# A change to a kernel

A Trainium2 kernel in raw Bass for eight cores. Each change is traced through the code before it is run; then its result is given, and at the end why.

## The inputs

From the reference program:

~~~python
kernel_name = 'mk_adj_resnorm_d1_adj_r2_81babd'
_drawn_inputs = setup_inputs
def setup_inputs(seed: int=0):
    np.random.seed(seed)
    _w = jnp.asarray
    def _rec_inputs():
        import jax
        import jax.numpy as jnp
        _gk = jax.random.key(seed)
        x = -0.000929 + 1 * jax.random.normal(jax.random.fold_in(_gk, 1), (2048, 256), jnp.float32)
        _w = (1.0 + jnp.arange(2048, dtype=jnp.float32)) ** (-0.5)
        _w = _w / _w.mean()
        _pij = jnp.clip(0.0078125 * _w[:, None] * _w[None, :], 0.0, 1.0)
        _a = jax.random.uniform(jax.random.fold_in(_gk, 2), (2048, 2048)) < _pij
        _af = _a.astype(jnp.float32)
        _af = _af * jax.random.uniform(jax.random.fold_in(_gk, 3), (2048, 2048), jnp.float32, 0.05, 5.22011)
        adj = _af
        return (x, adj)
    x, adj = _rec_inputs()
    def _L0_gnn_setup():
        import jax, jax.numpy as jnp
        import numpy as np
        N = 1024
        HID = 256
        H = 8
        key = jax.random.key(seed)
        ks = jax.random.split(key, 8)
        x = jax.random.normal(ks[0], (N, HID), dtype=jnp.float32)
        sp = jax.random.normal(ks[1], (N, N), dtype=jnp.float32)
        zero_mask = jax.random.uniform(ks[2], (N, N)) < 0.2
        spatial_encoding = jnp.where(zero_mask, 0.0, sp)
        edge_encoding = jax.random.normal(ks[3], (N, N), dtype=jnp.float32)
        s = 1.0 / np.sqrt(HID)
        Wq = jax.random.normal(ks[4], (HID, HID * H), dtype=jnp.float32) * s
        Wk = jax.random.normal(ks[5], (HID, HID * H), dtype=jnp.float32) * s
        Wv = jax.random.normal(ks[6], (HID, HID * H), dtype=jnp.float32) * s
        Wout = jax.random.normal(ks[7], (HID * H, HID), dtype=jnp.float32) * (1.0 / np.sqrt(HID * H))
        return {'x': x, 'spatial_encoding': spatial_encoding, 'edge_encoding': edge_encoding, 'Wq': Wq, 'Wk': Wk, 'Wv': Wv, 'Wout': Wout}
    _L0_gnn_all = _L0_gnn_setup()
    _L0_gnn_in = {k: v for k, v in _L0_gnn_all.items() if k in ('Wq', 'Wk', 'Wv', 'Wout')}
    del _L0_gnn_all
    return {'x': x, 'adj': adj, 'L0_gnn_Wq': _L0_gnn_in['Wq'], 'L0_gnn_Wk': _L0_gnn_in['Wk'], 'L0_gnn_Wv': _L0_gnn_in['Wv'], 'L0_gnn_Wout': _L0_gnn_in['Wout']}
def setup_inputs(seed=0):
    import zlib
    import numpy as np
    out = dict(_drawn_inputs(seed))
    spreads = {}
    factors = {}
    for name, (base, spread) in spreads.items():
        noise = np.random.default_rng([zlib.crc32(name.encode()), seed]).standard_normal(out[name].shape)
        drawn = base * np.exp(spread * noise) if base else spread * noise
        out[name] = jnp.asarray(drawn.astype(out[name].dtype))
    for name, factor in factors.items():
        out[name] = (out[name] * factor).astype(out[name].dtype)
    return out
~~~

## The kernel

This version passes the check below. Parts that the changes do not touch are left out, as marked.

~~~python
from contextlib import ExitStack
import concourse.bass as bass
from concourse import mybir
F32 = mybir.dt.float32
F32R = mybir.dt.float32r
ALU = mybir.AluOpType
ACT = mybir.ActivationFunctionType
AX = mybir.AxisListType
CORES = 8
P = 128
BANK = 512
MASKED = -1000000.0
EPS = 1e-5
def build_program(n, d, H):
    nc = bass.Bass("TRN2", target_bir_lowering=False, dynamic_dma_scratch_size=8192)
    R = n // H
    T = d // P
    ST = R // P
    CP = H // 2
    PAIRS = H // 2
    ITEMS = PAIRS * CP
    WIDE = ST * 2 * R
    HALF_SCALE = 0.5 * float(d) ** -0.5
    assert T == 2 and ST == 2 and 2 * R == BANK and 2 * d == BANK and H == CORES and CP == 4
# ... lines 25 to 29 left out
    wout = dram("wout", [H, P, T, d])
    x_t = dram("x_t", [PAIRS, P, T * 2 * R])
    x_n = dram("x_n", [PAIRS, P, 2 * ST * d])
    adj_t = dram("adj_t", [CP, P, ST * 2 * R])
# ... lines 34 to 36 left out
    def sb(name, shape, dt=F32):
        return ctx.enter_context(nc.sbuf_tensor(name, shape, dt))
    def sem(name):
        return ctx.enter_context(nc.semaphore(name))
    LOGITS = 10
    m_hi, m_lo = sb("m_hi", [P, CP, T, BANK], F32R), sb("m_lo", [P, CP, T, BANK], F32R)
    wv_hi, wv_lo = sb("wv_hi", [P, CP, T, BANK], F32R), sb("wv_lo", [P, CP, T, BANK], F32R)
    bias = sb("bias", [P, CP, WIDE])
    qk_hi, qk_lo = sb("qk_hi", [P, 2, 2, 2, R], F32R), sb("qk_lo", [P, 2, 2, 2, R], F32R)
    z_hi, z_lo = sb("z_hi", [P, 2, 2, 2, R], F32R), sb("z_lo", [P, 2, 2, 2, R], F32R)
    logits = [sb(f"logits{u}", [P, WIDE]) for u in range(LOGITS)]
    p_hi = [sb(f"p_hi{h}", [P, ST, BANK], F32R) for h in range(2)]
    p_lo = [sb(f"p_lo{h}", [P, ST, BANK], F32R) for h in range(2)]
    xa_hi, xa_lo = sb("xa_hi", [P, WIDE], F32R), sb("xa_lo", [P, WIDE], F32R)
    xb_hi, xb_lo = sb("xb_hi", [P, WIDE], F32R), sb("xb_lo", [P, WIDE], F32R)
# ... lines 52 to 62 stand in the diff
    eps, std, rstd = sb("eps", [P, 1]), sb("std", [P, ST]), sb("rstd", [P, ST])
    table_warm = sb("table_warm", [P, 2])
    wq_raw, wq_hi, wq_lo = wo_raw, wo_hi, wo_lo
    wk_raw = [raw[:, :].rearrange("p (k t e) -> p k t e", k=2, t=T) for raw in logits[LOGITS - CP:]]
# ... lines 67 to 73 stand in the diff
    wq_in, wk_in = [sem(f"wq_in{e}") for e in range(T)], [sem(f"wk_in{piece}") for piece in range(CP + 2)]
    adj_in, wv_in = [sem(f"adj_in{c}") for c in range(CP)], [sem(f"wv_in{c}") for c in range(CP)]
    xt_in, xn_in, wo_in, res_in = sem("xt_in"), sem("xn_in"), sem("wo_in"), sem("res_in")
    const_steps = sem("const_steps")
    wq_hi_ready, wq_lo_ready = sem("wq_hi_ready"), sem("wq_lo_ready")
    wk_hi_ready, wk_lo_ready = sem("wk_hi_ready"), sem("wk_lo_ready")
    filled, evicted = sem("filled"), sem("evicted")
    mk_hi_ready, q_hi_ready, z_hi_ready = sem("mk_hi_ready"), sem("q_hi_ready"), sem("z_hi_ready")
    wv_hi_ready, wv_lo_ready = sem("wv_hi_ready"), sem("wv_lo_ready")
    xt_hi_ready, xt_lo_ready = sem("xt_hi_ready"), sem("xt_lo_ready")
    xn_hi_ready, xn_lo_ready = sem("xn_hi_ready"), sem("xn_lo_ready")
    wo_hi_ready, wo_lo_ready = sem("wo_hi_ready"), sem("wo_lo_ready")
    mask_ready, bias_ready, masks_joined = sem("mask_ready"), sem("bias_ready"), sem("masks_joined")
    keep_ps, keep_ready = sem("keep_ps"), sem("keep_ready")
    max_steps = [sem(f"max_steps{h}") for h in range(2)]
    keymax_ps, rowmax_ready, maxes_ps, maxes_ready = (
        sem("keymax_ps"), sem("rowmax_ready"), sem("maxes_ps"), sem("maxes_ready"))
    shifted, last_shifted, exp_ready = sem("shifted"), sem("last_shifted"), sem("exp_ready")
# ... lines 92 to 99 stand in the diff
    stored = sem("stored")
    Z_LAG, O_LAG = CP, CP + 1
    LAST = PAIRS - 1
    BY_DVE = ITEMS - CP
    BY_POOL_TILES = 2 * BY_DVE
# ... lines 105 to 108 left out
    def fill_numbers():
# ... lines 110 to 114 left out
        for g in range(CP + 2, ITEMS - 1):
            order += [("q", g, 0), ("q", g, 1), ("s", g, 0), ("s", g, 1), ("z", g - Z_LAG, 0), ("z", g - Z_LAG, 1)]
        g = ITEMS - 1
        order += [("q", g, 0), ("q", g, 1), ("s", g, 0), ("z", g - Z_LAG, 0), ("z", g - Z_LAG, 1), ("s", g, 1)]
        for i in range(BY_DVE, ITEMS):
            order += [("z", i, 0), ("z", i, 1)]
        return {name: at for at, name in enumerate(order)}
# ... lines 122 to 136 left out
    def in_qk_home(i):
        return i in (ITEMS - 3, ITEMS - 1)
# ... lines 139 to 154 left out
    def tile_no(i, h):
        return 2 * i + h
    def logits_of(i, h):
        return logits[tile_no(i, h) % LOGITS]
    def sums_after(i):
        p, c = divmod(i, CP)
        return p * (2 * CP - 1) + 2 * c + 1
    def maxes_after(i):
        p, c = divmod(i, CP)
# ... lines 164 to 169 stand in the diff
        def load_xt(p):
            sp.dma_start(staging[:, :], x_t[p]).then_inc(xt_in, 16)
        def load_xn(p):
            sp.dma_start(staging[:, :], x_n[p]).then_inc(xn_in, 16)
# ... lines 174 to 185 left out
        def load_adj(c):
            sp.dma_start(bias[:, c, :], adj_t[c]).then_inc(adj_in[c], 16)
# ... lines 188 to 205 left out
        for p in range(1, PAIRS):
# ... lines 207 to 214 left out
            else:
                load_xn(p)
                for h in range(2 * p - 2, H):
# ... lines 218 to 223 left out
    def _(pe):
# ... lines 225 to 227 left out
        def warm_up():
            pe.wait_ge(const_steps, 2)
# ... lines 230 to 234 left out
        def stage_m(c):
            f = fill("m", c)
            claim(f, 1)
            for blocks in (slice(0, 1), slice(1, 2)) if c == 0 else (slice(0, 2),):
# ... lines 239 to 255 left out
                for e in range(T):
                    pe.wait_ge(wk_lo_ready, landed(e))
                    for t in range(T):
                        done = product(t, 0, 1, e, start=False, stop=e == T - 1)
            done.then_inc(filled, 1)
# ... lines 261 to 274 left out
        def stage_q_low(i, k):
# ... lines 276 to 278 left out
            for t in halves_of(f):
                for e in range(T):
                    done = pe.matmul(half_of(f, t), m_hi[:, c, e, k * d + t * P:k * d + (t + 1) * P],
                                     xt_cut(p, 1)[:, e, :], start=False, stop=e == T - 1)
            done.then_inc(filled, 1)
# ... lines 284 to 300 left out
        def stage_s_low(i, h):
            pe.wait_ge(evicted, fill("q", i, 1) + 1)
            for s in halves_of(fill("s", i, h)):
                for e in range(T):
                    done = s_product(i, h, s, 0, 1, e, start=False, stop=e == T - 1)
            done.then_inc(filled, 1)
# ... lines 307 to 312 left out
        def stage_z_high(i, h):
# ... lines 314 to 317 left out
            pe.wait_ge(p_hi_ready, tile_no(i, h) + 1)
            for at, t in enumerate(halves_of(f)):
                if at:
# ... lines 321 to 324 left out
        def stage_z_low(i, h):
            pe.wait_ge(p_lo_ready, tile_no(i, h) + 1)
            for t in halves_of(fill("z", i, h)):
                for s in range(ST):
                    done = z_product(i, h, t, 0, 1, s, start=False, stop=s == ST - 1)
            done.then_inc(filled, 1)
# ... lines 331 to 337 left out
        def stage_o_high(i, k):
# ... lines 339 to 341 left out
            elif c == k == 0:
                pe.wait_ge(y_added, 2 * ST * p)
# ... lines 344 to 348 left out
        def stage_o_low(i, k):
            c = i % CP
            pe.wait_ge(evicted, fill("z", i, 1) + 1)
            for t in range(T):
                for e in range(T):
                    done = o_product(i, k, t, 0, 1, e, start=False, stop=c == CP - 1 and k == 1 and e == T - 1)
            done.then_inc(o_ps, 1)
# ... lines 356 to 358 left out
        def stage_last_o(t):
            i = ITEMS - 1
# ... lines 361 to 366 left out
            for k in range(2):
                for e in range(T):
                    done = o_product(i, k, t, 0, 1, e, start=False, stop=k == 1 and e == T - 1)
            done.then_inc(o_ps, 1)
        def transpose_keymax(p, h):
            pe.wait_ge(max_steps[h], (p + 1) * STEPS)
            if h:
# ... lines 374 to 383 stand in the diff
                done = pe.transpose(ps_m[:, h * R + s * P:h * R + (s + 1) * P], keymax[h][:, s * P:(s + 1) * P],
                                    ident[:, :])
            done.then_inc(keymax_ps, 1)
        def spread_maxes(p, h):
            pe.wait_ge(rowmax_ready, 2 * p + h + 1)
            for s in range(ST):
                done = pe.transpose(ps_m[:, h * R + s * P:h * R + (s + 1) * P],
                                    rowmax[:, h, s:s + 1].to_broadcast([P, P]), ident[:, :])
# ... lines 392 to 411 stand in the diff
                             skip_group_check=True, **kw)
        def stage_y(p, h):
            pe.wait_ge(o_lo_ready, p + 1)
            pe.wait_ge(wo_lo_ready, 2 * p + h + 1)
            for s in range(ST):
                for e in range(T):
                    for a, b in ((0, 0), (0, 1), (1, 0)):
                        done = y_product(p, h, ps_o[:, h, s * d:(s + 1) * d], s, e, a, b,
                                         start=s == e == a == b == 0, stop=e == T - 1 and a == 1)
            done.then_inc(y_ps, 1)
        def last_y_product(s, h, e, a, b, **kw):
            return y_product(LAST, h, y_last(s, h), s, e, a, b, **kw)
        def stage_last_y():
# ... lines 425 to 445 stand in the diff
        stage_q(0, 0)
        stage_m(2)
        stage_q(0, 1)
# ... lines 449 to 473 left out
        for g in range(CP + 2, ITEMS - 1):
# ... lines 475 to 479 left out
            if c == 0:
                sum_probs(p - 2)
# ... lines 482 to 496 left out
        g, i = ITEMS - 1, BY_DVE - 1
        stage_q(g, 0)
        stage_o(i - 1, 0)
# ... lines 500 to 505 stand in the diff
        stage_z_low(i, 1)
        stage_s_high(g, 1)
        spread_maxes(LAST, 0)
        stage_s_low(g, 1)
        stage_o(i, 0)
        stage_o(i, 1)
        transpose_keymax(LAST, 1)
# ... lines 513 to 519 stand in the diff
        for i in range(BY_DVE + 1, ITEMS):
            for j in range(2):
                stage_z(i, j)
                stage_o(i - 1, j)
        stage_last_o(0)
        sum_probs(LAST)
# ... lines 526 to 528 left out
    def _(act):
        def cut_wq(e):
            act.wait_ge(wq_in[e], 16)
            act.activation(wq_hi[:, e, :], wq_raw[:, e, :], ACT.Copy).then_inc(wq_hi_ready, 1)
        def cut_wk(piece):
# ... lines 534 to 537 left out
            act.activation(wk_hi[c % 2][:, blocks, es], wk_raw[c][:, blocks, es], ACT.Copy).then_inc(wk_hi_ready, 1)
        def cut_m(c):
            act.wait_ge(filled, fill("m", c) + 1)
            for half, banks in parts_of(fill("m", c)):
                done = act.activation(m_hi[:, c, half, :], ps[:, banks, :], ACT.Copy, scale=HALF_SCALE)
            done.then_inc(mk_hi_ready, 1)
        def cut_wv(c):
            act.wait_ge(wv_in[c], 16)
            act.activation(wv_hi[:, c, :, :].rearrange("p t e -> p (t e)"), wv_raw[c][:, :],
                           ACT.Copy).then_inc(wv_hi_ready, 1)
        def cut_xt(p):
# ... lines 549 to 551 left out
            act.activation(xt_of(p)[0][:, :], staging[:, :], ACT.Copy).then_inc(xt_hi_ready, 1)
        def cut_xn(p):
# ... lines 554 to 558 left out
            act.activation(xa_hi[:, :], staging[:, :], ACT.Copy).then_inc(xn_hi_ready, 1)
        def cut_wo(p, h):
# ... lines 561 to 563 left out
            elif h == 0:
                act.wait_ge(y_ps, 2 * p - 1)
            elif p == LAST:
                act.wait_ge(o_ps, 2 * (ITEMS - 1))
            else:
                act.wait_ge(o_ps, 2 * CP * (p + 1))
                if p == LAST - 1:
                    act.wait_ge(filled, fill("s", ITEMS - 1, 1) + 1)
            act.activation(wo_cut(p, h, 0), wo_raw[:, :, :], ACT.Copy).then_inc(wo_hi_ready, 1)
        def cut_q(i, k):
            f = fill("q", i, k)
            act.wait_ge(filled, f + 1)
            if i >= 2:
                before = {2: 0, 3: 1, 4: 2, 5: 4}.get(i, i - 1)
                act.wait_ge(filled, fill("s", before, 1) + 1)
            for half, banks in parts_of(f):
                done = act.activation(qk_of(i)[0][:, :, half, k, :].rearrange("p h t r -> p t h r"),
                                      ps[:, banks, :].rearrange("p t (h r) -> p t h r", h=2), ACT.Copy)
            done.then_inc(q_hi_ready, 1)
        def copy_maxes(p, h):
            act.wait_ge(maxes_ps, 2 * p + h + 1)
# ... lines 585 to 590 stand in the diff
            else:
                act.wait_ge(last_shifted, tile_no(i, h) - BY_POOL_TILES + 1)
            act.activation(logits_of(i, h)[:, :], logits_of(i, h)[:, :], ACT.Exp, scale=2.0).then_inc(exp_ready, 1)
        def cut_p(i, h):
            act.wait_ge(exp_ready, tile_no(i, h) + 1)
            if i:
                act.wait_ge(filled, fill("z", i - 1, h) + 1)
            act.activation(p_hi[h][:, :, :].rearrange("p s e -> p (s e)"), logits_of(i, h)[:, :],
                           ACT.Copy).then_inc(p_hi_ready, 1)
        def cut_z(i, h):
            f = fill("z", i, h)
            act.wait_ge(filled, f + 1)
            if i > BY_DVE + 1:
                act.wait_ge(o_ps, 2 * (i - 1))
            elif 0 < i <= BY_DVE:
                act.wait_ge(o_ps, 2 * i)
            for half, banks in parts_of(f):
                done = act.activation(z_of(i)[0][:, half, :, h, :],
                                      ps[:, banks, :].rearrange("p t (k r) -> p t k r", k=2), ACT.Copy)
            done.then_inc(z_hi_ready, 1)
        def cut_o(p):
            act.wait_ge(o_ps, 2 * CP * (p + 1))
            if p == LAST - 1:
                act.wait_ge(filled, fill("s", ITEMS - 1, 1) + 1)
            act.activation(o_cut(p, 0).rearrange("p t h r -> p t (h r)"), ps_o[:, :, :],
                           ACT.Copy).then_inc(o_hi_ready, 1)
        def cut_last_o(t):
            act.wait_ge(o_ps, 2 * (ITEMS - 1) + t + 1)
            act.activation(o_cut(LAST, 0)[:, t, :, :].rearrange("p h r -> p (h r)"), ps_o[:, t, :],
                           ACT.Copy).then_inc(o_hi_ready, 1)
        for e in range(T):
# ... lines 622 to 627 stand in the diff
        cut_wq(1)
        cut_wk(2)
        cut_wk(3)
# ... lines 631 to 634 left out
        cut_q(0, 0)
        cut_wk(5)
        cut_m(2)
        cut_q(0, 1)
        cut_m(3)
        cut_wo(0, 0)
        for r in range(1, CP + 1):
            cut_q(r, 0)
            if r == 1:
                cut_xt(1)
            elif r < CP:
                cut_wv(2 * (r - 2))
            cut_q(r, 1)
            if 1 < r < CP:
                cut_wv(2 * (r - 2) + 1)
        copy_maxes(0, 0)
        cut_xn(0)
        exps(0, 0)
        cut_p(0, 0)
        copy_maxes(0, 1)
        cut_q(CP + 1, 0)
        exps(0, 1)
        cut_p(0, 1)
        cut_q(CP + 1, 1)
        cut_z(0, 0)
        cut_z(0, 1)
        exps(1, 0)
        cut_p(1, 0)
        exps(1, 1)
        cut_p(1, 1)
        cut_z(1, 0)
        for g in range(CP + 2, ITEMS - 1):
            p, c = divmod(g, CP)
            i = g - Z_LAG
            if c == 0:
                copy_maxes(p - 1, 0)
            cut_z(i - 1, 1)
            if c == 0:
                cut_q(g, 0)
                copy_maxes(p - 1, 1)
                exps(i, 0)
                cut_p(i, 0)
                cut_xn(p - 1)
                exps(i, 1)
                cut_p(i, 1)
                cut_q(g, 1)
                cut_o(p - 2)
                cut_wo(p - 2, 1)
            else:
# ... lines 684 to 686 left out
                cut_p(i, 0)
                cut_q(g, 0)
                exps(i, 1)
                cut_p(i, 1)
# ... lines 691 to 696 stand in the diff
        exps(i, 0)
        cut_p(i, 0)
        cut_q(g, 0)
# ... lines 700 to 717 stand in the diff
            cut_z(i - 1, 1)
            exps(i, 1)
            cut_p(i, 1)
            if i == BY_DVE + 1:
                cut_wo(LAST, 0)
            cut_z(i, 0)
# ... lines 724 to 734 stand in the diff
            pool.wait_ge(xt_hi_ready, p + 1)
            if p > 1:
                pool.wait_ge(max_steps[1], maxes_after(p * CP - 1))
            pool.tensor_tensor(xt_of(p)[1][:, :], staging[:, :], xt_of(p)[0][:, :],
                               ALU.subtract).then_inc(xt_lo_ready, 1)
        def cut_xn(p):
            pool.wait_ge(xn_hi_ready, p + 1)
            pool.tensor_tensor(xa_lo[:, :], staging[:, :], xa_hi[:, :], ALU.subtract).then_inc(xn_lo_ready, 1)
        def cut_wo(p, h):
            pool.wait_ge(wo_hi_ready, 2 * p + h + 1)
            pool.tensor_tensor(wo_cut(p, h, 1), wo_raw[:, :, :], wo_cut(p, h, 0),
                               ALU.subtract).then_inc(wo_lo_ready, 1)
        def cut_wv(c):
# ... lines 748 to 751 left out
            pool.tensor_tensor(wv_lo[:, c, :, :].rearrange("p t e -> p (t e)"), wv_raw[c][:, :],
                               wv_hi[:, c, :, :].rearrange("p t e -> p (t e)"),
                               ALU.subtract).then_inc(wv_lo_ready, 1)
        def make_mask(c):
            pool.wait_ge(adj_in[c], 16)
            pool.tensor_scalar(masks[c], bias[:, c, :], 0.0, None, ALU.is_equal).then_inc(mask_ready, 1)
# ... lines 758 to 772 stand in the diff
            pool.tensor_tensor(tile, tile, maxes[h][:, :].unsqueeze(1).to_broadcast([P, WIDE // R, R]),
                               ALU.subtract).then_inc(shifted, 1)
# ... lines 775 to 786 stand in the diff
                pool.tensor_tensor(total[:, :], total[:, :], prob[:, 0:BANK], ALU.add).then_inc(summed[h], 1)
                pool.wait_ge(summed[h], sums_after(i) - 1)
                pool.tensor_tensor(total[:, :], total[:, :], prob[:, BANK:WIDE], ALU.add).then_inc(summed[h], 1)
        pool.memset(ident[:, :], 0.0).then_inc(const_steps, 1)
        pool.wait_ge(const_steps, 1)
        pool.affine_select(out=ident[:, :], in_=ident[:, :], compare_op=ALU.not_equal, fill=1.0, base=0,
                           pattern=[[-1, P]], channel_multiplier=1).then_inc(const_steps, 1)
        pool.memset(eps[:, :], EPS)
        pool.memset(ones[:, :], 1.0).then_inc(const_steps, 1)
# ... lines 796 to 800 left out
        for c in range(CP):
            join_masks(c)
        for c in range(CP):
# ... lines 804 to 814 stand in the diff
            p, c = divmod(g, CP)
            i = g - Z_LAG
            shift(i, 0)
            shift(i, 1)
            if c == 1 and p > 1:
                cut_wo(p - 1, 0)
            sum_probs(i, 0)
            if c == 0:
                cut_xn(p - 1)
            sum_probs(i, 1)
            if c == 0:
                cut_wo(p - 2, 1)
# ... lines 827 to 837 stand in the diff
    @block.vector
    def _(dve):
        def cut_wq(e):
            dve.wait_ge(wq_hi_ready, e + 1)
            dve.tensor_tensor(wq_lo[:, e, :], wq_raw[:, e, :], wq_hi[:, e, :], ALU.subtract).then_inc(wq_lo_ready, 1)
        def cut_wk(piece):
            c, blocks, es = wk_pieces[piece]
            dve.wait_ge(wk_hi_ready, piece + 1)
            dve.tensor_tensor(wk_lo[c % 2][:, blocks, es], wk_raw[c][:, blocks, es], wk_hi[c % 2][:, blocks, es],
                              ALU.subtract).then_inc(wk_lo_ready, 1)
        def cut_m(c):
            dve.wait_ge(mk_hi_ready, c + 1)
            for half, banks in parts_of(fill("m", c)):
                done = dve.scalar_tensor_tensor(m_lo[:, c, half, :], ps[:, banks, :], HALF_SCALE, m_hi[:, c, half, :],
                                                ALU.mult, ALU.subtract)
            done.then_inc(evicted, 1)
        def make_bias(c):
            dve.wait_ge(mask_ready, c + 1)
            dve.scalar_tensor_tensor(bias[:, c, :], masks[c], 0.5 * MASKED, bias[:, c, :],
                                     ALU.mult, ALU.add).then_inc(bias_ready, 1)
        def make_keep():
            dve.wait_ge(keep_ps, 1)
            dve.tensor_scalar(keep[:, :], ps_m[:, 0:2 * ST].rearrange("p (s o) -> p s o", o=2)[:, :, 0],
                              2 * P - 0.5, None, ALU.is_lt).then_inc(keep_ready, 1)
        def cut_q(i, k):
            dve.wait_ge(q_hi_ready, 2 * i + k + 1)
            for half, banks in parts_of(fill("q", i, k)):
                hi, lo = (cut[:, :, half, k, :].rearrange("p h t r -> p t h r") for cut in qk_of(i))
                done = dve.tensor_tensor(lo, ps[:, banks, :].rearrange("p t (h r) -> p t h r", h=2), hi, ALU.subtract)
            done.then_inc(evicted, 1)
        def add_bias(i, h):
# ... lines 869 to 872 left out
            old = tile_no(i, h) - LOGITS
            if old >= 0:
                dve.wait_ge(summed[h], sums_after(old // 2))
                dve.wait_ge(p_lo_ready, old + 1)
            elif old >= -CP:
                dve.wait_ge(wv_lo_ready, old + CP + 1)
            new, offset = (raw.rearrange("p (s q) -> p s q", s=ST) for raw in (logits_of(i, h)[:, :], bias[:, c, :]))
            for half, banks in parts_of(f):
                done = dve.tensor_tensor(new[:, half, :], ps[:, banks, :], offset[:, half, :], ALU.add)
            done.then_inc(evicted, 1)
        def join_maxes(i, h):
            p, c = divmod(i, CP)
            new, key = logits_of(i, h), keymax[h]
            dve.wait_ge(evicted, fill("s", i, h) + 1)
            if c == 0:
                if p:
                    dve.wait_ge(keymax_ps, 2 * (p - 1) + h + 1)
                dve.tensor_tensor(key[:, :], new[:, 0:BANK], new[:, BANK:WIDE], ALU.max).then_inc(max_steps[h], 1)
            else:
                for s in range(ST):
                    dve.wait_ge(max_steps[h], p * STEPS + 2 * c - 1 + s)
                    dve.tensor_tensor(key[:, :], key[:, :], new[:, s * BANK:(s + 1) * BANK],
                                      ALU.max).then_inc(max_steps[h], 1)
            if c == CP - 1:
                dve.wait_ge(max_steps[h], (p + 1) * STEPS - 1)
                dve.tensor_tensor(key[:, 0:R], key[:, 0:R], key[:, R:BANK], ALU.max).then_inc(max_steps[h], 1)
        def reduce_maxes(p, h):
            dve.wait_ge(keymax_ps, 2 * p + h + 1)
            if h:
# ... lines 902 to 911 stand in the diff
            dve.tensor_tensor(p_lo[h][:, :, :].rearrange("p s e -> p (s e)"), logits_of(i, h)[:, :],
                              p_hi[h][:, :, :].rearrange("p s e -> p (s e)"),
                              ALU.subtract).then_inc(p_lo_ready, 1)
        def cut_z(i, h):
            dve.wait_ge(z_hi_ready, 2 * i + h + 1)
            for half, banks in parts_of(fill("z", i, h)):
                hi, lo = (cut[:, half, :, h, :] for cut in z_of(i))
                done = dve.tensor_tensor(lo, ps[:, banks, :].rearrange("p t (k r) -> p t k r", k=2), hi, ALU.subtract)
            done.then_inc(evicted, 1)
        def cut_o(p):
            dve.wait_ge(o_hi_ready, p + 1)
            hi, lo = (o_cut(p, part).rearrange("p t h r -> p t (h r)") for part in range(2))
            dve.tensor_tensor(lo, ps_o[:, :, :], hi, ALU.subtract).then_inc(o_lo_ready, 1)
        def cut_last_o(t):
            dve.wait_ge(o_hi_ready, LAST + t + 1)
            hi, lo = (o_cut(LAST, part)[:, t, :, :].rearrange("p h r -> p (h r)") for part in range(2))
            dve.tensor_tensor(lo, ps_o[:, t, :], hi, ALU.subtract).then_inc(o_lo_ready, 1)
        def sum_probs(i, h):
            total, prob = p_sum[h], logits_of(i, h)
            dve.wait_ge(exp_ready, tile_no(i, h) + 1)
            dve.wait_ge(summed[h], sums_after(i - 1))
            dve.tensor_tensor(total[:, :], total[:, :], prob[:, 0:BANK], ALU.add).then_inc(summed[h], 1)
            dve.wait_ge(summed[h], sums_after(i) - 1)
            dve.tensor_tensor(total[:, :], total[:, :], prob[:, BANK:WIDE], ALU.add).then_inc(summed[h], 1)
        def join_sums(p):
            for h in range(2):
# ... lines 938 to 943 stand in the diff
                dve.wait_ge(weight_ready, p)
            dve.reciprocal(rdenom[:, :, :].rearrange("p h s -> p (h s)"),
                           ps_m[:, 0:4 * ST].rearrange("p (s o) -> p s o", o=2)[:, :, 0]).then_inc(rdenom_ready, 1)
        def make_weights(p):
            dve.wait_ge(rdenom_ready, p + 1)
            if p:
                dve.wait_ge(y_added, 2 * ST * p)
            dve.tensor_tensor(weight[:, :, :], rdenom[:, :, :], keep[:, :].unsqueeze(1).to_broadcast([P, 2, ST]),
                              ALU.mult).then_inc(weight_ready, 1)
        def add_head(p, h):
            for s in range(ST):
                if p == h == 0:
                    dve.wait_ge(res_in, 16)
                else:
                    dve.wait_ge(y_added, ST * (2 * p + h - 1) + s + 1)
                dve.wait_ge(y_ps, 2 * p + h + 1)
                dve.wait_ge(weight_ready, p + 1)
# ... lines 961 to 986 stand in the diff
        cut_wk(0)
        cut_wq(1)
        cut_wk(1)
# ... lines 990 to 994 left out
        cut_q(0, 0)
# ... lines 996 to 998 left out
        cut_q(0, 1)
        make_bias(1)
        cut_m(3)
        for r in range(1, CP + 1):
            cut_q(r, 0)
# ... lines 1004 to 1009 left out
            cut_q(r, 1)
# ... lines 1011 to 1013 left out
            join_maxes(r - 1, 1)
            if r == 1:
                make_bias(3)
# ... lines 1017 to 1026 stand in the diff
        cut_p(1, 0)
        join_maxes(CP, 1)
        cut_p(1, 1)
        add_bias(CP + 1, 0)
# ... lines 1031 to 1033 left out
        cut_z(1, 0)
        for g in range(CP + 2, ITEMS - 1):
            p, c = divmod(g, CP)
            i = g - Z_LAG
# ... lines 1038 to 1043 stand in the diff
                make_weights(p - 2)
            cut_q(g, 1)
            cut_p(i, 0)
            if c == 0:
                cut_o(p - 2)
            cut_p(i, 1)
            if c == CP - 1:
                join_sums(p - 1)
# ... lines 1052 to 1056 left out
            else:
                add_bias(g, 1)
                add_head(p - 2, 0)
                join_maxes(g, 0)
                add_head(p - 2, 1)
                join_maxes(g, 1)
            if c == CP - 1:
                reduce_maxes(p, 0)
            cut_z(i, 0)
# ... lines 1066 to 1105 stand in the diff
        cut_last_o(1)
        normalise()
    ctx.close()
    return nc
def kernel(x, adj, L0_gnn_Wq, L0_gnn_Wk, L0_gnn_Wv, L0_gnn_Wout):
# ... lines 1111 to 1114 left out
    H = wq.shape[1] // d
    R, T, CP, ST, PAIRS = n // H, d // P, H // 2, n // H // P, H // 2
    lay = np.ascontiguousarray
    shared = {
        "wk_t": lay(wk.reshape(d, CP, 2, T, P).transpose(1, 4, 2, 3, 0)),
        "wv": lay(wv.reshape(T, P, CP, 2 * d).transpose(2, 1, 0, 3).reshape(CP, P, T * 2 * d)),
        "wout": lay(wout.reshape(H, T, P, d).transpose(0, 2, 1, 3)),
        "x_t": lay(x.reshape(PAIRS, 2, R, T, P).transpose(0, 4, 3, 1, 2).reshape(PAIRS, P, T * 2 * R)),
# ... lines 1123 to 1125 left out
    for b in range(CORES):
        rows = adj[b::H]
        in_maps.append(dict(
            shared,
            wq_t=lay(wq[:, b * d:(b + 1) * d].reshape(d, T, P).transpose(2, 1, 0)),
            adj_t=lay(rows.reshape(R, ST, P, CP, 2).transpose(3, 2, 1, 4, 0).reshape(CP, P, ST * 2 * R)),
            x_res=lay(x[b::H].reshape(ST, P, d).transpose(1, 0, 2)),
        ))
    nc = build_program(n, d, H)
    r = run_bass_kernel_spmd(nc, in_maps, core_ids=list(range(CORES)))
    outs = [r.results[b]["out"].transpose(1, 0, 2).reshape(R, d) for b in range(CORES)]
    return lay(np.stack(outs, axis=1).reshape(n, d))
~~~

## The check

Each version is built for the chip and then run in the instruction-level simulator with its race detector on. The run must end, and the outputs must be finite and agree with the reference within bounds. A version can fail by a data race, a semaphore race, a deadlock, NaN or inf, wrong values, a read of memory that it has not written, or a refusal by the build. The simulator fills memory that was never written with NaN and refuses most reads of bytes that still belong to an earlier tile.

## Change 1, to the kernel above

~~~diff
--- before.py
+++ after.py
@@ -52,11 +52,11 @@
     staging, wo_raw = sb("staging", [P, WIDE]), sb("wo_raw", [P, T, d])
     wo_hi, wo_lo = sb("wo_hi", [P, T, d], F32R), sb("wo_lo", [P, T, d], F32R)
     acc = sb("acc", [P, ST, d])
-    den_hi, den_lo = sb("den_hi", [P, 2, R], F32R), sb("den_lo", [P, 2, R], F32R)
     keymax = [sb(f"keymax{h}", [P, BANK]) for h in range(2)]
     maxes = [sb(f"maxes{h}", [P, R]) for h in range(2)]
     rowmax = sb("rowmax", [P, 2, ST])
     p_sum = [sb(f"p_sum{h}", [P, BANK]) for h in range(2)]
+    den_hi, den_lo, ones_r = sb("den_hi", [P, 2, R], F32R), sb("den_lo", [P, 2, R], F32R), sb("ones_r", [P, 2], F32R)
     ident, ones = sb("ident", [P, P]), sb("ones", [P, 2])
     keep, rdenom, weight = sb("keep", [P, ST]), sb("rdenom", [P, 2, ST]), sb("weight", [P, 2, ST])
     stats, moments = sb("stats", [P, ST, 6]), sb("moments", [P, ST, 2])
@@ -67,7 +67,7 @@
     wv_raw = logits[LOGITS - CP:]
     wk_hi, wk_lo = ([cut[:, :, :].rearrange("p k (t e) -> p k t e", t=T) for cut in cuts] for cuts in (p_hi, p_lo))
     masks = [wv_lo[:, c, :, :].rearrange("p t e -> p (t e)") for c in range(CP)]
-    all_masked = p_sum[1]
+    all_masked = den_hi[:, :, :].rearrange("p h r -> p (h r)")
     ps = ctx.enter_context(nc.psum_tensor("ps_ring", [P, 5, BANK], F32))
     ps_m = ctx.enter_context(nc.psum_tensor("ps_misc", [P, BANK], F32))
     ps_o = ctx.enter_context(nc.psum_tensor("ps_o", [P, 2, BANK], F32))
@@ -92,8 +92,9 @@
     summed = [sem(f"summed{h}") for h in range(2)]
     p_hi_ready, p_lo_ready = sem("p_hi_ready"), sem("p_lo_ready")
     o_ps, o_hi_ready, o_lo_ready = sem("o_ps"), sem("o_hi_ready"), sem("o_lo_ready")
-    sums_joined, denom_ps, rdenom_ready, weight_ready = (
-        sem("sums_joined"), sem("denom_ps"), sem("rdenom_ready"), sem("weight_ready"))
+    sums_joined, den_hi_ready, den_lo_ready = sem("sums_joined"), sem("den_hi_ready"), sem("den_lo_ready")
+    ones_ready, denom_ps, rdenom_ready, weight_ready = (
+        sem("ones_ready"), sem("denom_ps"), sem("rdenom_ready"), sem("weight_ready"))
     y_ps, y_added = sem("y_ps"), sem("y_added")
     stats_ready, moments_ready, std_ready, rstd_ready, normed = (
         sem("stats_ready"), sem("moments_ready"), sem("std_ready"), sem("rstd_ready"), sem("normed"))
@@ -164,6 +165,8 @@
         return p * STEPS + 2 * c + (2 if c == CP - 1 else 1)
     def y_last(s, h):
         return ps[:, 2 * s + h, 0:d]
+    def last_y_no(s, h):
+        return 2 * LAST + 2 * s + h
     block = ctx.enter_context(nc.Block())
     @block.sync
     def _(sp):
@@ -374,10 +377,12 @@
                 pe.wait_ge(rowmax_ready, 2 * p + 1)
                 if p == 0:
                     pe.wait_ge(maxes_ready, 1)
+                elif p == LAST:
+                    pe.wait_ge(last_shifted, 1)
             elif p:
                 pe.wait_ge(maxes_ready, 2 * p)
                 if p > 1:
-                    pe.wait_ge(rdenom_ready, p - 1)
+                    pe.wait_ge(rdenom_ready, p if p == LAST else p - 1)
             else:
                 pe.wait_ge(keep_ready, 1)
             for s in range(ST):
@@ -392,20 +397,23 @@
             done.then_inc(maxes_ps, 1)
         def count_masked():
             pe.wait_ge(masks_joined, 2 * CP - 1)
-            pe.wait_ge(const_steps, 3)
+            pe.wait_ge(ones_ready, 1)
             for s in range(ST):
                 for k in range(2):
                     done = pe.matmul(ps_m[:, 2 * s:2 * s + 2], all_masked[:, k * R + s * P:k * R + (s + 1) * P],
-                                     ones[:, :], start=k == 0, stop=k == 1)
+                                     ones_r[:, :], start=k == 0, stop=k == 1)
             done.then_inc(keep_ps, 1)
         def sum_probs(p):
-            pe.wait_ge(sums_joined, 2 * (p + 1))
-            pe.wait_ge(maxes_ready, min(2 * p + 4, H))
+            pe.wait_ge(den_lo_ready, p + 1)
+            pe.wait_ge(maxes_ready, min(2 * p + 4, H - 2))
+            if p == LAST:
+                pe.wait_ge(last_shifted, 2 * CP)
             for h in range(2):
                 for s in range(ST):
                     at = 2 * (ST * h + s)
-                    done = pe.matmul(ps_m[:, at:at + 2], p_sum[h][:, s * P:(s + 1) * P], ones[:, :],
-                                     start=True, stop=True)
+                    for den in (den_hi, den_lo):
+                        done = pe.matmul(ps_m[:, at:at + 2], den[:, h, s * P:(s + 1) * P], ones_r[:, :],
+                                         start=den is den_hi, stop=den is den_lo)
             done.then_inc(denom_ps, 1)
         def y_product(p, h, y, s, e, a, b, **kw):
             return pe.matmul(y, o_cut(p, a)[:, e, h, s * P:(s + 1) * P], wo_cut(p, h, b)[:, e, :],
@@ -425,21 +433,25 @@
             pe.wait_ge(wo_lo_ready, H)
             pe.wait_ge(evicted, fill("z", ITEMS - 1, 1) + 1)
             pe.wait_ge(o_hi_ready, LAST + 1)
-            for h in range(2):
-                for s in range(ST):
+            for s in range(ST):
+                for h in range(2):
                     for b in range(2):
                         last_y_product(s, h, 0, 0, b, start=b == 0, stop=False)
             pe.wait_ge(o_lo_ready, LAST + 1)
-            for h in range(2):
-                for s in range(ST):
+            for s in range(ST):
+                for h in range(2):
                     last_y_product(s, h, 0, 1, 0, start=False, stop=False)
             pe.wait_ge(o_hi_ready, LAST + 2)
             for h in range(2):
-                for s in range(ST):
-                    for b in range(2):
-                        last_y_product(s, h, 1, 0, b, start=False, stop=False)
-                    pe.wait_ge(o_lo_ready, LAST + 2)
-                    last_y_product(s, h, 1, 1, 0, start=False, stop=True).then_inc(y_ps, 1)
+                for b in range(2):
+                    last_y_product(0, h, 1, 0, b, start=False, stop=False)
+            pe.wait_ge(o_lo_ready, LAST + 2)
+            for h in range(2):
+                last_y_product(0, h, 1, 1, 0, start=False, stop=True).then_inc(y_ps, 1)
+            for h in range(2):
+                for b in range(2):
+                    last_y_product(1, h, 1, 0, b, start=False, stop=False)
+                last_y_product(1, h, 1, 1, 0, start=False, stop=True).then_inc(y_ps, 1)
         warm_up()
         stage_m(0)
         stage_m(1)
@@ -500,6 +512,7 @@
         stage_q(g, 1)
         stage_o(i - 1, 1)
         stage_s(g, 0)
+        sum_probs(LAST - 1)
         stage_z(i, 0)
         stage_z_high(i, 1)
         transpose_keymax(LAST, 0)
@@ -513,7 +526,6 @@
         stage_z_high(BY_DVE, 0)
         spread_maxes(LAST, 1)
         stage_z_low(BY_DVE, 0)
-        sum_probs(LAST - 1)
         stage_y(LAST - 1, 0)
         stage_y(LAST - 1, 1)
         stage_z(BY_DVE, 1)
@@ -585,6 +597,15 @@
             if p:
                 act.wait_ge(shifted, tile_no(p * CP - 1, h) + 1)
             act.activation(maxes[h][:, :], ps_m[:, h * R:(h + 1) * R], ACT.Copy).then_inc(maxes_ready, 1)
+        def cut_sums(p):
+            act.wait_ge(sums_joined, 2 * (p + 1))
+            if p:
+                act.wait_ge(denom_ps, p)
+            else:
+                act.wait_ge(keep_ps, 1)
+            for h in range(2):
+                done = act.activation(den_hi[:, h, :], p_sum[h][:, 0:R], ACT.Copy)
+            done.then_inc(den_hi_ready, 1)
         def exps(i, h):
             if tile_no(i, h) < BY_POOL_TILES:
                 act.wait_ge(shifted, tile_no(i, h) + 1)
@@ -622,6 +643,7 @@
             act.dma_start(wq_raw[:, e, :], wq_t[:, e, :]).then_inc(wq_in[e], 16)
         act.wait_ge(const_steps, 3)
         act.activation(table_warm[:, :], ones[:, :], ACT.Exp)
+        act.activation(ones_r[:, :], ones[:, :], ACT.Copy).then_inc(ones_ready, 1)
         cut_wk(0)
         cut_wq(0)
         cut_wk(1)
@@ -691,6 +713,7 @@
                 cut_q(g, 1)
             if c == CP - 1:
                 cut_xt(p + 1)
+                cut_sums(p - 1)
             cut_z(i, 0)
         g, i = ITEMS - 1, BY_DVE - 1
         cut_z(i - 1, 1)
@@ -700,18 +723,17 @@
         exps(i, 1)
         cut_p(i, 1)
         cut_q(g, 1)
+        cut_sums(LAST - 1)
         cut_z(i, 0)
         cut_xn(LAST)
         cut_z(i, 1)
-        copy_maxes(LAST, 0)
         exps(BY_DVE, 0)
         cut_p(BY_DVE, 0)
         cut_o(LAST - 1)
         cut_wo(LAST - 1, 1)
-        copy_maxes(LAST, 1)
-        cut_z(BY_DVE, 0)
         exps(BY_DVE, 1)
         cut_p(BY_DVE, 1)
+        cut_z(BY_DVE, 0)
         for i in range(BY_DVE + 1, ITEMS):
             exps(i, 0)
             cut_p(i, 0)
@@ -724,11 +746,13 @@
         act.wait_ge(const_steps, 3)
         act.activation(table_warm[:, :], ones[:, :], ACT.Sqrt)
         cut_z(ITEMS - 1, 1)
+        cut_sums(LAST)
         cut_wo(LAST, 1)
         for t in range(T):
             cut_last_o(t)
-        act.wait_ge(moments_ready, ST)
-        act.activation(std[:, :], moments[:, :, 1], ACT.Sqrt, bias=eps[:, :]).then_inc(std_ready, 1)
+        for s in range(ST):
+            act.wait_ge(moments_ready, s + 1)
+            act.activation(std[:, s:s + 1], moments[:, s, 1:2], ACT.Sqrt, bias=eps[:, :]).then_inc(std_ready, 1)
     @block.gpsimd
     def _(pool):
         def cut_xt(p):
@@ -758,15 +782,17 @@
         def join_masks(c):
             pool.wait_ge(mask_ready, c + 1)
             if c == 0:
-                pool.tensor_tensor(all_masked[:, :], masks[c][:, 0:BANK], masks[c][:, BANK:WIDE],
+                pool.tensor_tensor(all_masked, masks[c][:, 0:BANK], masks[c][:, BANK:WIDE],
                                    ALU.mult).then_inc(masks_joined, 1)
             else:
                 for s in range(ST):
                     pool.wait_ge(masks_joined, 2 * c - 1 + s)
-                    pool.tensor_tensor(all_masked[:, :], all_masked[:, :], masks[c][:, s * BANK:(s + 1) * BANK],
+                    pool.tensor_tensor(all_masked, all_masked, masks[c][:, s * BANK:(s + 1) * BANK],
                                        ALU.mult).then_inc(masks_joined, 1)
         def shift(i, h):
             pool.wait_ge(maxes_ready, 2 * (i // CP) + h + 1)
+            if i == 1:
+                pool.wait_ge(shifted, 2)
             if h == 0 and i > 1 and i % CP:
                 pool.wait_ge(max_steps[1], maxes_after(i + Z_LAG - 1))
             tile = logits_of(i, h)[:, :].rearrange("p (k q) -> p k q", q=R)
@@ -775,12 +801,12 @@
         def sum_probs(i, h):
             p, c = divmod(i, CP)
             total, prob = p_sum[h], logits_of(i, h)
+            if i >= BY_DVE:
+                pool.wait_ge(p_lo_ready, tile_no(i, h) + 1)
             pool.wait_ge(exp_ready, tile_no(i, h) + 1)
             if c == 0:
                 if p:
-                    pool.wait_ge(denom_ps, p)
-                else:
-                    pool.wait_ge(keep_ps, 1)
+                    pool.wait_ge(den_lo_ready, p)
                 pool.tensor_tensor(total[:, :], prob[:, 0:BANK], prob[:, BANK:WIDE], ALU.add).then_inc(summed[h], 1)
             else:
                 pool.wait_ge(summed[h], sums_after(i - 1))
@@ -804,11 +830,12 @@
             cut_wv(c)
         shift(0, 0)
         cut_xn(0)
-        shift(0, 1)
+        pool.wait_ge(shifted, 2)
         sum_probs(0, 0)
-        sum_probs(0, 1)
+        pool.wait_ge(p_lo_ready, 2)
         shift(1, 0)
         shift(1, 1)
+        sum_probs(0, 1)
         sum_probs(1, 0)
         sum_probs(1, 1)
         for g in range(CP + 2, ITEMS):
@@ -827,11 +854,13 @@
             if c == CP - 1 and p < LAST:
                 cut_xt(p + 1)
         cut_xn(LAST)
+        sum_probs(BY_DVE, 0)
         cut_wo(LAST - 1, 1)
-        sum_probs(BY_DVE, 0)
         sum_probs(BY_DVE, 1)
         for i in range(BY_DVE + 1, ITEMS):
             sum_probs(i, 0)
+            if i < ITEMS - 1:
+                sum_probs(i, 1)
             if i == BY_DVE + 1:
                 cut_wo(LAST, 0)
         cut_wo(LAST, 1)
@@ -902,10 +931,16 @@
                 dve.wait_ge(maxes_ready, 2 * p + 1)
             dve.tensor_reduce(rowmax[:, h, :], ps_m[:, h * R:(h + 1) * R].rearrange("p (s k) -> p s k", s=ST), AX.X,
                               ALU.max).then_inc(rowmax_ready, 1)
+        def shift_second():
+            dve.wait_ge(maxes_ready, 2)
+            dve.wait_ge(shifted, 1)
+            tile = logits_of(0, 1)[:, :].rearrange("p (k q) -> p k q", q=R)
+            dve.tensor_tensor(tile, tile, maxes[1][:, :].unsqueeze(1).to_broadcast([P, WIDE // R, R]),
+                              ALU.subtract).then_inc(shifted, 1)
         def shift(i, h):
-            dve.wait_ge(maxes_ready, 2 * (i // CP) + h + 1)
+            dve.wait_ge(maxes_ps, 2 * LAST + (1 if tile_no(i, h) == BY_POOL_TILES else 2))
             tile = logits_of(i, h)[:, :].rearrange("p (k q) -> p k q", q=R)
-            dve.tensor_tensor(tile, tile, maxes[h][:, :].unsqueeze(1).to_broadcast([P, WIDE // R, R]),
+            dve.tensor_tensor(tile, tile, ps_m[:, h * R:(h + 1) * R].unsqueeze(1).to_broadcast([P, WIDE // R, R]),
                               ALU.subtract).then_inc(last_shifted, 1)
         def cut_p(i, h):
             dve.wait_ge(p_hi_ready, tile_no(i, h) + 1)
@@ -938,6 +973,11 @@
                 total = p_sum[h]
                 dve.wait_ge(summed[h], sums_after(CP * p + CP - 1))
                 dve.tensor_tensor(total[:, 0:R], total[:, 0:R], total[:, R:BANK], ALU.add).then_inc(sums_joined, 1)
+        def cut_sums(p):
+            dve.wait_ge(den_hi_ready, p + 1)
+            for h in range(2):
+                done = dve.tensor_tensor(den_lo[:, h, :], p_sum[h][:, 0:R], den_hi[:, h, :], ALU.subtract)
+            done.then_inc(den_lo_ready, 1)
         def invert_sums(p):
             dve.wait_ge(denom_ps, p + 1)
             if p:
@@ -961,26 +1001,23 @@
                 dve.scalar_tensor_tensor(acc[:, s, :], ps_o[:, h, s * d:(s + 1) * d], weight[:, h, s:s + 1],
                                          acc[:, s, :], ALU.mult, ALU.add).then_inc(y_added, 1)
         def add_last(s, h):
-            done = 2 * ST * LAST
-            dve.wait_ge(y_ps, 2 * LAST + 2 * h + s + 1)
+            dve.wait_ge(y_ps, last_y_no(s, h) + 1)
             dve.wait_ge(weight_ready, LAST + 1)
-            dve.wait_ge(y_added, done + s + 1 if h else done)
+            dve.wait_ge(y_added, 2 * ST * LAST + (2 * s + 1 if h else 0))
             dve.scalar_tensor_tensor(acc[:, s, :], y_last(s, h), weight[:, h, s:s + 1],
                                      acc[:, s, :], ALU.mult, ALU.add).then_inc(y_added, 1)
         def normalise():
-            for h in range(2):
-                for s in range(ST):
+            for s in range(ST):
+                for h in range(2):
                     add_last(s, h)
-            for s in range(ST):
-                dve.wait_ge(y_added, 2 * ST * LAST + ST + s + 1)
+                dve.wait_ge(y_added, 2 * ST * LAST + 2 * (s + 1))
                 dve.bn_stats(stats[:, s, :], acc[:, s, :]).then_inc(stats_ready, 1)
-            for s in range(ST):
                 dve.wait_ge(stats_ready, s + 1)
                 dve.bn_aggr(moments[:, s, :], stats[:, s, :]).then_inc(moments_ready, 1)
-            dve.wait_ge(std_ready, 1)
-            dve.reciprocal(rstd[:, :], std[:, :]).then_inc(rstd_ready, 1)
-            dve.wait_ge(rstd_ready, 1)
             for s in range(ST):
+                dve.wait_ge(std_ready, s + 1)
+                dve.reciprocal(rstd[:, s:s + 1], std[:, s:s + 1]).then_inc(rstd_ready, 1)
+                dve.wait_ge(rstd_ready, s + 1)
                 dve.tensor_scalar(acc[:, s, :], acc[:, s, :], moments[:, s, 0:1], rstd[:, s:s + 1],
                                   ALU.subtract, ALU.mult).then_inc(normed, 1)
         cut_wq(0)
@@ -1017,10 +1054,11 @@
         add_bias(CP, 0)
         reduce_maxes(0, 1)
         add_bias(CP, 1)
+        shift_second()
+        cut_q(CP + 1, 0)
         cut_p(0, 0)
-        cut_q(CP + 1, 0)
+        cut_p(0, 1)
         cut_q(CP + 1, 1)
-        cut_p(0, 1)
         cut_z(0, 0)
         join_maxes(CP, 0)
         cut_z(0, 1)
@@ -1038,6 +1076,8 @@
             if c == 0:
                 reduce_maxes(p - 1, 1)
             cut_z(i - 1, 1)
+            if c == 0:
+                cut_sums(p - 2)
             cut_q(g, 0)
             if c == 0:
                 invert_sums(p - 2)
@@ -1066,40 +1106,42 @@
         g, i = ITEMS - 1, BY_DVE - 1
         cut_z(i - 1, 1)
         cut_q(g, 0)
+        join_sums(LAST - 1)
         cut_q(g, 1)
+        cut_sums(LAST - 1)
         cut_p(i, 0)
         cut_p(i, 1)
         add_bias(g, 0)
+        invert_sums(LAST - 1)
         join_maxes(g, 0)
         cut_z(i, 0)
         reduce_maxes(LAST, 0)
-        join_sums(LAST - 1)
         cut_z(i, 1)
         shift(BY_DVE, 0)
         add_bias(g, 1)
         join_maxes(g, 1)
         cut_p(BY_DVE, 0)
         reduce_maxes(LAST, 1)
+        make_weights(LAST - 1)
         cut_o(LAST - 1)
         shift(BY_DVE, 1)
         shift(BY_DVE + 1, 0)
-        invert_sums(LAST - 1)
-        make_weights(LAST - 1)
+        add_head(LAST - 1, 0)
+        cut_p(BY_DVE, 1)
         cut_z(BY_DVE, 0)
-        cut_p(BY_DVE, 1)
-        add_head(LAST - 1, 0)
         add_head(LAST - 1, 1)
         for i in range(BY_DVE + 1, ITEMS):
             cut_p(i, 0)
             shift(i, 1)
             cut_z(i - 1, 1)
-            cut_p(i, 1)
             if i + 1 < ITEMS:
                 shift(i + 1, 0)
+            cut_p(i, 1)
             cut_z(i, 0)
-            sum_probs(i, 1)
+        sum_probs(ITEMS - 1, 1)
+        join_sums(LAST)
         cut_z(ITEMS - 1, 1)
-        join_sums(LAST)
+        cut_sums(LAST)
         cut_last_o(0)
         invert_sums(LAST)
         make_weights(LAST)
~~~

### Trace

1. The diff, hunk by hunk:
 - Buffers: `den_hi`, `den_lo` move; `ones_r` ([P, 2], F32R) is new.
 - `all_masked` moves from `p_sum[1]` to `den_hi`.
 - Semaphores `den_hi_ready`, `den_lo_ready`, `ones_ready` are new; `last_y_no` numbers the final products.
 - PE: `transpose_keymax` gains waits for LAST; `count_masked` and `sum_probs` use F32R operands; `stage_last_y` is reordered by row tile; `sum_probs(LAST - 1)` moves before `stage_z(i, 0)`.
 - ACT: `cut_sums` and the `ones_r` copy are added; `copy_maxes(LAST, 0)` and `copy_maxes(LAST, 1)` are removed; `cut_z(BY_DVE, 0)` moves; the square root is split per `s`.
 - Pool: `shift(0, 1)` leaves; waits on `shifted` and `p_lo_ready` appear; `sum_probs` is reordered and takes more of the last items.
 - DVE: `shift_second` and `cut_sums` are added; the late `shift` reads `ps_m` instead of `maxes`; `normalise` and the tail are reordered.

2. Constants: n = 2048, d = 256, H = 8, so CP = 4, PAIRS = 4, LAST = 3, ITEMS = 16, BY_DVE = 12, BY_POOL_TILES = 24.

3. New operands. `ones_r` is a tensor of 8 bytes per partition. It is written by `act.activation(ones_r..., ACT.Copy).then_inc(ones_ready, 1)` after `const_steps` 3, and `count_masked` waits `ones_ready` 1. Its later readers follow on the same PE queue, so the data has landed. `den_hi` is wholly written by `join_masks(0)` before being multiplied. The late `shift` has one PSUM input and one SBUF input; the Trainium skill's PSUM page allows at most one PSUM tensor input for a VectorE instruction, so this is legal.

4. Can `cut_sums(0)` on ACT overwrite the mask in `den_hi` too early? It waits `keep_ps` 1, which `count_masked` raises on its last matmul. For later p it waits `denom_ps` p, after the previous readers of both `den` halves. `den_lo` is written behind `den_hi_ready`, so it inherits that order. Pool restarts `p_sum` for p > 0 behind `den_lo_ready` p, after both readers. For p = 0 the wait is dropped because `p_sum[1]` no longer holds the mask.

5. `shift_second` on tile (0, 1). `shifted` goes 0 to 1 by Pool's `shift(0, 0)`. DVE waits `shifted` 1 before raising it to 2. Pool waits 2 before `sum_probs(0, 0)`, and `shift(1, h)` waits 2 again. The increments of the two engines are therefore ordered. `maxes[1]` is covered by `maxes_ready` 2. The tile's own `add_bias` write was waited for through `evicted` in `join_maxes(0, 1)`, and that reader ended before the maxima could exist.

6. Could the early reorder wedge? Pool waits `p_lo_ready` 2, raised by DVE `cut_p(0, 1)`, which needs ACT `exps(0, 1)` and so `shifted` 2, already raised by DVE. ACT reaches that after `cut_q(CP + 1, 0)`, whose `s(4, 1)` fill waits for nothing that Pool does behind its `p_lo_ready` 2 wait. `add_bias(5, 1)` needs `summed[1]` 1, from Pool's `sum_probs(0, 1)` after `shift(1, 1)`; DVE's `cut_p(0, 1)` precedes it. No cycle among the printed lines; PE lines 449 to 473 are left out.

7. The removed `copy_maxes` calls carry increments of `maxes_ready`, one each. Producers after the change: `copy_maxes(0, 0)` and `copy_maxes(0, 1)` give 2. In the ACT loop, g runs 6 to 14, and `if c == 0` holds at g = 8 and g = 12, giving `copy_maxes(1, ...)` and `copy_maxes(2, ...)`, 4 more. Total 6. Before the change the two LAST calls made 8, which matches the old bound `min(2 * p + 4, H)`, so the left-out ACT lines 684 to 686 hold no further copy. The new bound `H - 2` = 6 agrees.

8. Every waiter on `maxes_ready` at the end, then:
 - `transpose_keymax(LAST, 0)`: `2 * p` = 6, met.
 - PE `sum_probs(2)` and `sum_probs(3)`: min(8, 6) and min(10, 6), both 6, met.
 - Pool `shift` up to i = 11: 2·2 + 1 + 1 = 6, met.
 - DVE late `shift`: now waits `maxes_ps`, not `maxes_ready`.
 - DVE `reduce_maxes(p, h)`: the kernel prints `if h:` on line 901, and the hunk that starts at line 902 opens with the unchanged context line `dve.wait_ge(maxes_ready, 2 * p + 1)`. No exception for LAST stands between them.

9. Is `reduce_maxes(LAST, 1)` still called? Yes: the DVE tail keeps it after `cut_p(BY_DVE, 0)` and before `make_weights(LAST - 1)`. It waits 2·3 + 1 = 7, while `maxes_ready` stops at 6. The seventh increment was `copy_maxes(LAST, 0)`, which is gone. DVE stops there.

10. Does DVE get that far? `join_sums(2)` needs Pool's sums of item 11. ACT issues both exponentials of that item before `cut_q(15, 1)` and `cut_sums(2)`, so `den_lo_ready` 3 follows. PE `sum_probs(2)` gives `denom_ps` 3, DVE `invert_sums(2)` gives `rdenom_ready` 3, and `transpose_keymax(LAST, 0)` asks for exactly 3. `reduce_maxes(LAST, 0)` has h = 0 and skips the bad wait. `shift(BY_DVE, 0)` needs `maxes_ps` 7, from `spread_maxes(LAST, 0)`, and raises `last_shifted` 1, which `transpose_keymax(LAST, 1)` accepts. No printed line stops the run sooner.

11. Consequence on the other engines: `spread_maxes(LAST, 1)` waits `rowmax_ready` 8, which only the blocked instruction raises, so PE stops. ACT's `exps(BY_DVE, 1)` waits `last_shifted` 2 from a DVE instruction behind the block, and Pool's `sum_probs(BY_DVE, 1)` waits `p_lo_ready` likewise. Nothing can free DVE.

12. Remaining places, briefly. The final products use bank `2 * s + h`, and `last_y_no` gives 6, 7, 8, 9 in the new issue order; `add_last` waits one more each time, in step. The per-`s` square roots wait `moments_ready` s + 1, raised in order.

13. Weighing: the unmet wait of 7 against a final count of 6 holds on every schedule, and no race or illegal operand was found ahead of it. The forecast is a deadlock, with DVE held in `reduce_maxes(LAST, 1)`.

Verdict before the run: it deadlocks (chance of passing: 3 in 100).

### Result

The version deadlocked.

~~~text
DeadlockException: Deadlock detected!
simulate(): machine quiescent with 5 timeline(s) still parked — deadlock:
  Core 0: DVE is stuck at I-3865 (EventSemaphore, just before kernel.py:932): maxes_ready (Sem148) is 6 and must be >= 7. Everything found on this core that adds to it has run; ACT I-2767 (Activation, kernel.py:599) is the last in program order.
  Core 0: ACT is stuck at I-2885 (EventSemaphore, just before kernel.py:614): last_shifted (Sem150) is 1 and must be >= 2. DVE I-3873 (TensorTensor, kernel.py:943) would add 1, but comes 8 instructions after I-3865, where DVE is stuck; 6 more instructions would add to it.
  Core 0: PE is stuck at I-2163 (EventSemaphore, just before kernel.py:395): rowmax_ready (Sem146) is 7 and must be >= 8. DVE I-3866 (TensorReduce, kernel.py:932) would add 1, but comes 1 instruction after I-3865, where DVE is stuck.
  Core 0: PL is stuck at I-3216 (EventSemaphore, just before kernel.py:810): p_lo_ready (Sem155) is 25 and must be >= 26. DVE I-3885 (TensorTensor, kernel.py:947) would add 1, but comes 20 instructions after I-3865, where DVE is stuck; 6 more instructions would add to it.
  Core 0: SP is stuck at I-94 (EventSemaphore, just before kernel.py:185): wo_lo_ready (Sem137) is 6 and must be >= 7. PL I-3233 (TensorTensor, kernel.py:769) would add 1, but comes 17 instructions after I-3216, where PL is stuck; 1 more instruction would add to it.
~~~

## Trying a fix

Step 9 of the trace found this fault: the message's DVE wait, `maxes_ready` 6 against 7, is the one in `reduce_maxes(LAST, 1)`. The repair must drop only that wait, since `keymax_ps` 8 already follows `last_shifted` 1, the replacement reader's completion.

~~~diff
--- before.py
+++ after.py
@@ -928,5 +928,5 @@
         def reduce_maxes(p, h):
             dve.wait_ge(keymax_ps, 2 * p + h + 1)
-            if h:
+            if h and p < LAST:
                 dve.wait_ge(maxes_ready, 2 * p + 1)
             dve.tensor_reduce(rowmax[:, h, :], ps_m[:, h * R:(h + 1) * R].rearrange("p (s k) -> p s k", s=ST), AX.X,
~~~

For LAST, `transpose_keymax(LAST, 1)` waits for `last_shifted` 1 before raising `keymax_ps` to 8, so the reduction still follows the read of the first half of `ps_m`. It can then raise `rowmax_ready` to 8, which frees PE, and the shifts free ACT and Pool. Earlier pairs keep their wait. The main risk is a hidden fault in the reordered tail or in left-out lines; the printed counts there agree, so a pass is likely. Chance of passing: 86 in 100.

The patched version passed the check.

The run confirms that the tail completes without this wait, with no race reported there; the patched version was not run on a chip. The patch cures the fault and gives up no overlap and no part of the change. The try's "must drop only that wait" is too strong: waiting for `last_shifted` 1 there when p is LAST would order the same read, since `shift(BY_DVE, 0)` comes earlier on DVE.

## Why change 1 failed

The case turns on a count: a wait for more than every remaining instruction can add is never met, whatever the schedule. That comes from the code and the result of the run. Before the change, `copy_maxes(LAST, 0)` supplied the missing increment. A chip would hang too, since the Trainium skill's page on hangs names unsatisfiable semaphore waits as a cause (not run).

The trace in hindsight. The forecast was right, and steps 7 to 9, which decided it, hold. Step 11 agrees with the message on PE, ACT and Pool; it leaves out SP, held on `wo_lo_ready` behind Pool. Step 7 ruled out a further copy in left-out ACT lines by inference from the old bound; the reported 6 settles that. Steps 6 and 10 passed over left-out PE lines, and the result shows that nothing stopped the run before this wait. The failing run did not settle the races closed in step 12, nor those of step 4 for LAST; the patched version keeps those lines and passed with the race detector on.

To carry over. When a change removes a copy that also increments a semaphore, recount that semaphore's final total and compare it with every remaining wait on it, the last loop trip included; then ask whether the hazard that each wait guarded still exists.
